# A change to a kernel

A Trainium2 kernel in raw Bass. Each change is traced through the code before it is run; then its result is given, and at the end why.

## The inputs

From the reference program:

~~~python
kernel_name = 'mk_gnn_resnorm_d1_gnn_r16_c835c6'
~~~

The reference program's inputs, by name, type and shape:

~~~text
x: float32 [6250, 256]
src: int32 [100000]
dst: int32 [100000]
edge_attr_32: float32 [100000, 32]
edge_type_3: int32 [100000]
L0_gnn_weights: float32 [3, 3, 256, 256]
L0_gnn_roots: float32 [3, 256, 256]
L0_gnn_biases: float32 [3, 256]
L0_gnn_edge_w: float32 [32, 256]
L0_gnn_edge_b: float32 [256]
~~~

## The kernel

This version passes the check below. Parts that the changes do not touch are left out, as marked.

~~~python
# ... lines 1 to 11 stand in the diff
    spans = [(int(tile(128 * k - 32, -1)) if k else 0, min(782, int(tile(128 * (k + 1), 1)) + 1)) for k in range(49)]
# ... lines 13 to 25 stand in the diff
    import numpy as np
    _, place, spans, blocks, starts, first = plan()
# ... lines 28 to 36 stand in the diff
                if j < spans[k][0]:
                    limits[1, j] = min(limits[1, j], 128 * k - 32)
                else:
                    limits[0, j] = max(limits[0, j], 128 * (k + 1))
    return np.ascontiguousarray(limits.reshape(2, 7, 128).transpose(2, 0, 1))
def gnn_program(nc, x_in, src, dst, edge_attr, edge_type, weights, roots, biases, edge_w, edge_b,
                src_t, dst_t, typ_t, head, head7, head4, due, out):
    F32, F32R, BF16, I32 = mybir.dt.float32, mybir.dt.float32r, mybir.dt.bfloat16, mybir.dt.int32
    ALU = mybir.AluOpType
    ACT = mybir.ActivationFunctionType
    AX = mybir.AxisListType
    DVE = mybir.EngineType.DVE
    N, E, D, R, L = 6250, 100000, 256, 3, 3
    NT = 782
    LAST = E - 128 * (NT - 1)
    NP = NT // 2
    CH = 7
    CL = NT - 128 * (CH - 1)
# ... lines 55 to 57 left out
    NB = 49
    NLAST = N - 128 * (NB - 1)
    NG = NQ = 196
    XR, SR, TR, AR = 12, 8, 3, 6
    XB, XT, TB = 4, 2, 4
    PAD = 1000000
    BR = 196
# ... lines 65 to 68 left out
    attr_t = nc.dram_tensor("attr_t", (NG, 64, 512), F32).ap()
# ... lines 70 to 72 left out
    order, _, _, blocks, starts, first = plan()
    def rows(k):
        return 128 if blocks[k] < NB - 1 else NLAST
    def tiles_of(g):
        return 4 if g < NG - 1 else NT - 4 * (NG - 1)
# ... lines 78 to 81 left out
    with ctx:
        def sb(name, shape, dt=F32):
            return ctx.enter_context(nc.sbuf_tensor(name, shape, dt))
        def sem(name):
            return ctx.enter_context(nc.semaphore(name))
        def sems(name, n):
            return [sem(f"{name}{i}") for i in range(n)]
        acc = sb("acc", [128, 2, ACC])
        accf = acc[:, :, :].rearrange("p h k -> p (h k)")
        idx = sb("idx", [128, NT], I32)
        kr = sb("kr", [128, NT], BF16)
        lo = sb("lo", [128, NT])
        hb = sb("hb", [128, NT], BF16)
        xg = sb("xg", [128, XR, D])
        S = sb("S", [128, SR, WK])
        at = sb("at", [128, TR, 512], F32R)
        hs = sb("hs", [128, 3, 4, 64])
# ... lines 99 to 108 left out
        brow = sb("brow", [128, BR], I32)
# ... lines 110 to 117 left out
        xblk = sb("xblk", [128, XB, D])
        xT = sb("xT", [128, XT, D])
        t = sb("t", [128, TB, D])
        x0b = lo[:, 0:2 * D].rearrange("p (i d) -> p i d", i=2)
# ... lines 122 to 127 left out
        p_dst, p_typ, p_head = (accf[:, P0 + NT * i:P0 + NT * (i + 1)].bitcast(I32) for i in range(3))
        p_off = accf[:, P0 + 3 * NT:P0 + 4 * NT]
        p_out = accf[:, P0 + 2 * NT:P0 + 3 * NT]
        p_ew = accf[:, P0 + 4 * NT:P0 + 4 * NT + D]
        p_high = accf[:, P0 + 4 * NT + D:P0 + 4 * NT + 2 * D]
        HZ = (128 * R * NB + 128) // 2 * D // 128
        reach = [min(p for p in range(NG) if first[order[p]] <= k < first[order[p]] + 4) for k in range(NB)]
# ... lines 135 to 139 left out
        assert early == [0, 1, 2, 3] + list(range(early[4], NB)) and len(clear_step) == len(later)
        assert all(P0 >= 384 * 4 and P0 + 4 * NT + 2 * D <= 384 * early[4] for k in early)
        assert [clear_step[q] for q in sorted(clear_step)] == later
        assert all(q < 2 * reach[k] for q, k in clear_step.items())
# ... lines 144 to 147 left out
        bank = [ctx.enter_context(nc.psum_tensor(f"bank{i}", [128, 512], F32)) for i in range(8)]
        pE = bank[0:2]
        pA = bank[2:4]
        pT = bank[4]
        pH = bank[5]
        steps_of = bank[5][:, 0:148]
        pD = bank[6:8]
        s_cst, s_id, s_zc, s_one, s_ez = (sem(n) for n in ("s_cst", "s_id", "s_zc", "s_one", "s_ez"))
        s_src, s_dst, s_typ, s_ew, s_due = (sem(n) for n in ("s_src", "s_dst", "s_typ", "s_eww", "s_due"))
        s_hd, s_br = sem("s_hd"), sem("s_br")
        s_pf, s_pt, s_pc, s_wsb = (sem(n) for n in ("s_pf", "s_pt", "s_pc", "s_wsb"))
        s_ch = sem("s_ch")
        s_z0 = sem("s_z0")
        s_flag = sem("s_flag")
        s_g = sems("s_g", XR)
        s_e, s_m, s_r, s_S, s_sc, s_acc = (sem(n) for n in ("s_e", "s_m", "s_r", "s_S", "s_sc", "s_acc"))
        s_an = sems("s_an", 3)
        s_hi, s_lo, s_tr, s_atc = sem("s_hi"), sem("s_lo"), sem("s_tr"), sem("s_atc")
        s_ao = sems("s_ao", TR)
        s_at = sems("s_at", TR)
        s_oh, s_ob, s_cn, s_cm, s_inv, s_df = (sem(n) for n in (
            "s_oh", "s_ob", "s_cn", "s_cm", "s_inv", "s_df"))
        s_w = sem("s_w")
        s_xl = sems("s_xl", XB)
        s_x0 = sems("s_x0", 2)
        s_xt, s_xc, s_d0, s_d1, s_f0, s_f1, s_nm, s_z = (sem(n) for n in (
            "s_xt", "s_xc", "s_d0", "s_d1", "s_f0", "s_f1", "s_nm", "s_z"))
# ... lines 175 to 180 stand in the diff
                     "pe": ("tensor", 1), "dve": ("vector", 1)}
        s_gen = {p: sem(f"s_gen_{p}") for p in producers}
        s_turn = {p: sem(f"s_turn_{p}") for p in ("sync", "gpsimd", "scalar", "tensor", "vector")}
        block = ctx.enter_context(nc.Block())
# ... lines 185 to 205 stand in the diff
        def slot(l, j):
            return 4 * ((l * NQ + j // 4) % (SR // 4)) + j % 4
        end = starts[-1] + 16
        G_x, G_sum = xg[:, 0, :], xg[:, 3, :]
        G_w, G_at = xg[0:33, 1, :], xg[0:33, 2, 0:128]
        G_eq, G_eqb, G_tri = xg[:, 4, 0:128], xg[:, 4, 128:256], xg[:, 5, 0:128]
        G_h = xg[:, 6:9, :]
        G_key, G_lo, G_hb, G_bef, G_ok, G_row, G_dump = (xg[:, 9, c:c + 1] for c in range(7))
        G_inv = xg[:, 9, 8:11]
        G_src, G_dst, G_node, G_hi, G_typ = (xg[:, 9, c:c + 1].bitcast(I32) for c in range(12, 17))
        G_one = xg[:, 5, 128:256].bitcast(BF16)[:, 0:147]
        G_an = hs[:, 0, 0, 0:32]
        G_T = t[:, 0:4, :].rearrange("p a (b c) -> p (a b) c", c=128)
        G_t, G_x0, G_xb = xT[:, 0, :], xT[:, 1, :], xblk[:, 0, :]
        G_pk, G_pc = bank[0][:, 256:384], pH[:, 0:147]
        def start_steps():
            return [
                ("load", lambda e, i: e.dma_start(G_w[0:32, :], edge_w)),
# ... lines 224 to 245 left out
        def edge_steps(l, n):
            steps = [
                ("load", lambda e, i: e.dma_start(G_an[0:n, :], edge_attr[bass.ds(i * 128, n), :])),
                ("pe", lambda e, i: e.transpose(pT[0:32, 0:128], G_an, ident[:, :])),
                ("act", lambda e, i: e.activation(G_at[0:32, :], pT[0:32, 0:128], ACT.Copy)),
                ("pe", lambda e, i: e.matmul(pE[0][:, 0:256], G_at, G_w, start=True, stop=True)),
# ... lines 252 to 258 left out
                ("dve", lambda e, i: e.scalar_tensor_tensor(G_hb, G_hi, 3.0, G_typ, ALU.mult, ALU.add)),
                (f"swdge{l}", lambda e, i: e.indirect_dma_start(
                    out=G_x, out_offset=None, in_=xs[l],
                    in_offset=bass.IndirectOffsetOnAxis(ap=G_src, axis=0))),
                ("dve", lambda e, i: e.tensor_tensor(G_x, G_x, pE[0][:, 0:256], ALU.mult)),
                ("act", lambda e, i: e.activation(G_x, G_x, ACT.Relu)),
                ("dve", lambda e, i: e.scalar_tensor_tensor(G_key, G_hb, 128.0, G_lo, ALU.mult, ALU.subtract)),
                ("dve", lambda e, i: e.tensor_scalar(G_key, G_key, 0.5, None, ALU.add)),
# ... lines 267 to 270 left out
                ("dve", lambda e, i: e.tensor_reduce(G_bef, G_eqb, AX.X, ALU.add)),
# ... lines 272 to 275 left out
                ("dve", lambda e, i: e.tensor_tensor(G_row, G_row, G_dump, ALU.add)),
# ... lines 277 to 279 left out
                (f"swdge{l}", lambda e, i: e.indirect_dma_start(
                    out=sums, out_offset=bass.IndirectOffsetOnAxis(ap=G_dst, axis=0), in_=G_sum, in_offset=None,
                    compute_op=ALU.add, oob_is_err=True)),
            ]
            if l == 0:
                steps += [
                    ("dve", lambda e, i: e.tensor_scalar(oh_a[:, 0, :], iota[:, 1:129], G_lo, 0.5, ALU.add,
# ... lines 287 to 289 left out
                    ("dve", lambda e, i: e.tensor_tensor(inv[:, :], inv[:, :], G_pc, ALU.add)),
# ... lines 291 to 304 left out
        def mix_all(e, n):
            for m in range(4):
                for h in range(2):
                    ins = e.matmul(pD[m // 2][0:n, 256 * (m % 2):256 * (m % 2) + 256], G_T[:, 2 * m + h, 0:n],
                                   W[:, 2 * ((m - 1) % 4) + h, :], start=(h == 0), stop=(h == 1))
            return ins
        def node_steps(l, n):
            tt = G_t[0:n, :]
            steps = [
# ... lines 314 to 325 left out
                ("dve", lambda e, i: e.tensor_tensor(tt, pD[0][0:n, 0:256], bias[0:n, :], ALU.add)),
            ] + [
                ("dve", lambda e, i, m=m: e.scalar_tensor_tensor(
                    tt, pD[m // 2][0:n, 256 * (m % 2):256 * (m % 2) + 256], G_inv[0:n, m - 1:m], tt,
                    ALU.mult, ALU.add)) for m in (1, 2, 3)
            ] + [
                ("dve", lambda e, i: e.scalar_tensor_tensor(tt, tt, 0.0, G_xb[0:n, :], ALU.max, ALU.add)),
            ]
            if l == L - 1:
                b, m, d, r = bst[0:n, 0, :], mv[0:n, 0, :], sd[0:n, 0, :], rs[0:n, 0, :]
                steps += [
                    ("load", lambda e, i: e.dma_start(G_x0[0:n, :], x_in[bass.ds(i * 128, n), :])),
                    ("dve", lambda e, i: e.tensor_tensor(tt, tt, G_x0[0:n, :], ALU.add)),
# ... lines 339 to 345 left out
        def general(eng, name):
            done = dict.fromkeys(producers, 0)
            last = [None]
            def phase(steps, i0=0, times=1):
# ... lines 350 to 358 left out
                            step(eng, i).then_inc(s_gen[p], producers[p][1])
                        prev = (p, now[p] + turn * per[p])
                mine = any(producers[p][0] == name for p, _ in steps)
                if producers[steps[0][0]][0] == name and last[0]:
                    eng.wait_ge(s_gen[last[0]], done[last[0]])
                if mine and times == 1:
                    issue(i0, 0)
                elif mine:
                    with eng.Fori(i0, i0 + times) as i:
                        issue(i, i - i0)
                for p in producers:
                    done[p] += times * per[p]
                last[0] = steps[-1][0]
            if name == "sync":
                eng.wait_ge(s_z0, 2)
                eng.wait_ge(s_pc, 3)
                eng.wait_ge(s_atc, 1)
# ... lines 376 to 382 stand in the diff
                phase(edge_steps(l, 128))
                phase(edge_steps(l, 128), 1, NT - 2)
                phase([("dve", lambda e, i: e.memset(G_node, PAD))])
                phase(edge_steps(l, LAST), NT - 1)
                if l == 0:
                    phase(count_steps())
                phase(node_steps(l, 128), 0, NB - 1)
                phase(node_steps(l, NLAST), NB - 1)
            if name == "sync":
                eng.wait_ge(s_gen["load"], done["load"])
                for l in range(L):
                    eng.wait_ge(s_gen[f"swdge{l}"], done[f"swdge{l}"])
        def both(eng, name, fast):
            eng.wait_ge(s_flag, 2)
            late = eng.value_load(flag[0:1, 0:1], min_val=0, max_val=128 * 128 * CH + 128 * CH)
            with eng.If(late == 0):
                fast()
            with eng.Else():
                general(eng, name)
        @block.sync
        def _(eng):
            eng.dma_start(idx[:, :], src_t).then_inc(s_src, 16)
            eng.dma_start(p_dst, dst_t).then_inc(s_dst, 16)
            eng.dma_start(p_head, head[0:1, 0:NT].broadcast_to([128, NT])).then_inc(s_hd, 16)
            eng.dma_start(p_typ, typ_t).then_inc(s_typ, 16)
            def load_weights(l):
                if l:
                    eng.wait_ge(s_rd, NB * l)
                for i in range(R):
                    eng.dma_start(W[:, 2 * i:2 * i + 2, :],
                                  weights[l, i].rearrange("(h p) o -> p h o", p=128)).then_inc(s_w, 16)
                eng.dma_start(W[:, 6:8, :], roots[l].rearrange("(h p) o -> p h o", p=128)).then_inc(s_w, 16)
                eng.dma_start(bias[:, :], biases[l:l + 1, :].broadcast_to([128, D])).then_inc(s_w, 16)
# ... lines 416 to 427 stand in the diff
                eng.dma_start(attr_t[g, :, 0:w], at[0:64, g % TR, 0:w].bitcast(F32)).then_inc(s_ao[g % TR], 16)
            def reload_attr(l, g):
                G = l * NG + g
                eng.wait_ge(s_e, l * NP + 2 * max(0, g - TR + 1))
                w = 128 * tiles_of(g)
                eng.dma_start(at[0:64, G % TR, 0:w].bitcast(F32), attr_t[g, :, 0:w]).then_inc(s_at[G % TR], 16)
            def load_x(l, k):
                K, n = NB * l + k, rows(k)
                if K >= XB:
                    eng.wait_ge(s_rd, K - XB + 1)
                eng.dma_start(xblk[0:n, K % XB, :], xs[l][128 * blocks[k]:128 * blocks[k] + n, :]).then_inc(s_xl[K % XB], 16)
            def load_x0(k):
                n = rows(k)
                if k >= 2:
                    eng.wait_ge(s_ax, k - 1)
                eng.dma_start(x0b[0:n, k % 2, :], x_in[128 * blocks[k]:128 * blocks[k] + n, :]).then_inc(s_x0[k % 2], 16)
            def store(l, k):
                K, n = NB * l + k, rows(k)
                if l < L - 1:
                    eng.wait_ge(s_rd, K + 1)
                else:
                    eng.wait_ge(s_no, k + 1)
                eng.dma_start(xs[l + 1][128 * blocks[k]:128 * blocks[k] + n, :], t[0:n, K % TB, :]).then_inc(s_xo[K % TB], 16)
            for g in range(3):
                load_attr(g)
            def fast():
                for l in range(L):
                    late = (13, 9, 15)[l]
                    for q in range(-4, end):
                        if l == 0 and q % 2 == 0:
                            if 3 <= q // 2 + 4 < NG:
                                load_attr(q // 2 + 4)
                            if 0 <= q // 2 < NG:
                                keep_attr(q // 2)
                        if l and q % 2 == 0 and q // 2 + 2 < NG:
                            reload_attr(l, q // 2 + 2)
                        if q == 0:
# ... lines 465 to 468 left out
                            for k in range(XB):
                                load_x(l, k)
                            if l == L - 1:
                                load_x0(0)
                                load_x0(1)
                        if q == 8 and l:
                            load_weights(l)
                        for k in starting(q, 8 if l else 12):
                            if k + XB < NB:
                                load_x(l, k + XB)
                        for k in starting(q, 9):
                            if l == L - 1 and k + 2 < NB:
                                load_x0(k + 2)
                        for k in starting(q, late):
                            store(l, k)
                    if l == 0:
                        for i in range(TR):
                            eng.wait_ge(s_ao[i], 16 * uses(1, i, TR, NG))
                for i in range(TB):
                    eng.wait_ge(s_xo[i], 16 * uses(L, i, TB, NB))
            both(eng, "sync", fast)
        @block.gpsimd
# ... lines 491 to 496 stand in the diff
                              base=0, pattern=[[-1, 128]], channel_multiplier=1).then_inc(s_id, 1)
            eng.iota(iota[:, :], [[1, 148]], base=-1, channel_multiplier=0,
                     allow_small_or_imprecise_dtypes=True).then_inc(s_cst, 1)
            eng.memset(ones[:, :], 1.0).then_inc(s_cst, 1)
            eng.memset(mask[:, :], HIGH).then_inc(s_cst, 1)
            eng.memset(eps[:, :], 1e-5).then_inc(s_cst, 1)
            eng.memset(diff[:, :], 0.0).then_inc(s_df, 1)
            for i, (fill, b) in enumerate(((0.5, 0), (-0.5, 1), (0.5, -127))):
                eng.wait_ge(s_df, i + 1)
                eng.affine_select(out=diff[:, :], in_=diff[:, :], compare_op=ALU.not_equal, fill=fill,
                                  base=b, pattern=[[-1, 128]], channel_multiplier=1).then_inc(s_df, 1)
            def gather(l, j):
                n = l * NT + j
                if n >= XR:
                    eng.wait_ge(s_sc, 2 * ((n - XR) // 2 + 1))
                eng.indirect_dma_start(
                    out=xg[:, n % XR, :], out_offset=None, in_=xs[l],
                    in_offset=bass.IndirectOffsetOnAxis(ap=idx[:, tile(j):tile(j) + 1], axis=0)).then_inc(s_g[n % XR], 16)
# ... lines 515 to 517 left out
            def fast():
                for l in range(L):
                    if l:
                        for i in range(TB):
                            eng.wait_ge(s_xo[i], 16 * uses(l, i, TB, NB))
                    for j in range(0 if l else XR, NT):
                        gather(l, j)
            both(eng, "gpsimd", fast)
        @block.scalar
        def _(eng):
            eng.dma_start(base[:, :], head7).then_inc(s_due, 16)
            eng.dma_start(duet[:, :, :], due).then_inc(s_due, 16)
            eng.dma_start(brow[:, :], head4).then_inc(s_br, 16)
            eng.wait_ge(s_ez, 1)
            for i in range(2):
                eng.dma_start(p_ew[32 * i:32 * i + 32, :], edge_w).then_inc(s_ew, 16)
            eng.dma_start(p_ew[64:65, :], edge_b.rearrange("(a n) -> a n", a=1)).then_inc(s_ew, 16)
            def clear(a, b):
# ... lines 536 to 542 stand in the diff
                eng.wait_ge(s_tr, g + 1)
                if g >= TR:
                    eng.wait_ge(s_e, 2 * (g - TR + 1))
                    eng.wait_ge(s_ao[g % TR], 16 * (g // TR))
                eng.activation(at[0:64, g % TR, 0:w], pT[0:64, 0:w], ACT.Copy).then_inc(s_atc, 1)
            eng.wait_ge(s_zc, 1)
            clear(0, 384 * 4)
            high(0)
            clear(384 * early[4], ACC)
            attr_copy(0)
            def root(k):
                par, n = k % 2, rows(k)
                eng.wait_ge(s_st, k + 1)
                eng.activation(sd[0:n, par, :], mv[0:n, par, 1:2], ACT.Sqrt, bias=eps[0:n, :]).then_inc(s_sq, 1)
            def norm(k):
                K, par, n = NB * (L - 1) + k, k % 2, rows(k)
                eng.wait_ge(s_nm, k + 1)
                eng.activation(t[0:n, K % TB, :], t[0:n, K % TB, :], ACT.Identity, scale=rs[0:n, par, :],
                               bias=nm[0:n, par, :]).then_inc(s_no, 1)
            def fast():
                for l in range(L):
                    for q in range(-6, end):
                        Q = l * NP + q
                        if 0 <= q < NP:
# ... lines 567 to 569 left out
                        if l == 0 and q % 2 == 0 and 1 <= (q + 2) // 2 < NG:
                            attr_copy((q + 2) // 2)
                        for k in [k for k in range(NB) if q == turn_step(k) + 1]:
                            K, n = NB * l + k, rows(k)
                            eng.wait_ge(s_xt, K + 1)
                            if K >= XT:
                                eng.wait_ge(s_d0, K - XT + 1)
                            eng.activation(xT[:, K % XT, :].rearrange("p (h n) -> p h n", h=2)[:, :, 0:n],
                                           pT[:, 0:256].rearrange("p (h n) -> p h n", h=2)[:, :, 0:n],
                                           ACT.Copy).then_inc(s_xc, 1)
                        if l == 0 and q % 2 == 0 and 1 <= (q + 6) // 2 < NG:
                            high((q + 6) // 2)
                        if l == 0 and 0 <= q + 1 < NP:
                            for j in (2 * q + 2, 2 * q + 3):
                                if j == 0:
                                    eng.wait_ge(s_pc, 2)
                                if j >= AR:
                                    eng.wait_ge(s_sc, j - AR + 1)
# ... lines 588 to 591 left out
                        if l < L - 1:
                            for k in starting(q, 5 if l else 7):
                                eng.wait_ge(s_d1, NB * l + k + 1)
# ... lines 595 to 604 left out
        def _(eng):
# ... lines 606 to 611 left out
            def attr_turn(g):
                eng.wait_ge(s_lo, g + 1)
                eng.wait_ge(s_atc, g)
                eng.wait_ge(s_xc, turned[0])
                for i in range(tiles_of(g)):
                    last = eng.transpose(pT[0:64, 128 * i:128 * i + 128], hs[:, g % 3, i, :], ident[:, :])
                last.then_inc(s_tr, 1)
# ... lines 619 to 621 left out
            def edge_weights(l, q):
                Q = l * NP + q
                g = q // 2
                sl, times = ring(l, g, TR, NG)
                if q % 2 == 0:
                    if l == 0:
                        eng.wait_ge(s_atc, g + 1)
                    else:
                        eng.wait_ge(s_at[sl], 16 * (times - uses(1, sl, TR, NG)))
# ... lines 631 to 635 left out
                for i in range(2):
                    c = 256 * (q % 2) + 128 * i
                    for p in range(2):
                        last = eng.matmul(pE[Q % 2][:, 256 * i:256 * i + 256], at[:, sl, c:c + 128],
                                          wsb[:, p, :], start=(p == 0), stop=(p == 1))
                last.then_inc(s_e, 1)
            def collect(l, q):
                V = l * NP + q
                eng.wait_ge(s_r, V + 1)
                if V >= 2:
                    eng.wait_ge(s_acc, 2 * (V - 1))
                eng.wait_ge(s_S, q // 2 + 1 + l * NQ)
                if l == 0:
                    eng.wait_ge(s_ob, q // 2 + 1)
                    eng.wait_ge(s_oh, 2 * V + 2)
                    for i in range(2):
                        eng.matmul(pA[V % 2][:, 384:384 + HW], oh_a[:, (2 * V + i) % AR, :],
                                   oh_b[:, slot(l, 2 * q + i), :], start=(i == 0), stop=(i == 1))
                for i in range(2):
                    n = 2 * V + i
                    for h in range(2):
                        last = eng.matmul(pA[V % 2][:, 192 * i + 96 * h:192 * i + 96 * h + 96],
                                          xg[:, n % XR, 128 * h:128 * h + 128], S[:, slot(l, 2 * q + i), :],
                                          start=True, stop=True)
# ... lines 660 to 666 stand in the diff
                    eng.wait_ge(s_inv, 2 * k - 1)
                eng.wait_ge(s_cn, min(NP, starts[k] - 1))
                eng.matmul(pA[V % 2][:, 400:403], diff[:, :], cnt[:, 3 * blocks[k]:3 * blocks[k] + 3],
                           start=True, stop=True).then_inc(s_cm, 1)
            def turn_x(l, k):
                K, n = NB * l + k, rows(k)
                eng.wait_ge(s_xl[K % XB], 16 * (K // XB + 1))
                if K:
                    eng.wait_ge(s_xc, K)
                if l == 0:
                    eng.wait_ge(s_atc, min(NG, turn_step(k) // 2 + 2))
                    turned[0] += 1
                for h in range(2):
                    last = eng.transpose(pT[:, 128 * h:128 * h + n], xblk[0:n, K % XB, 128 * h:128 * h + 128],
                                         ident[0:n, 0:n])
                last.then_inc(s_xt, 1)
            def mix(l, k, m):
# ... lines 684 to 689 stand in the diff
                if m == 0 and 0 < k < NB - 1:
                    eng.wait_ge(s_f0, K)
                if m == 0:
                    if k == 0:
                        eng.wait_ge(s_w, 80 * (l + 1))
                if m == 1:
                    eng.wait_ge(s_acc, l * NT + acc_by(k))
                if m == 2 and 0 < k < NB - 1:
                    eng.wait_ge(s_f1, K)
                for h in range(2):
                    r = m - 1
                    a = (acc[:, h, 384 * blocks[k] + r:384 * blocks[k] + r + 3 * (n - 1) + 1:3] if m
                         else xT[:, K % XT, 128 * h:128 * h + n])
# ... lines 703 to 708 stand in the diff
                    for q in range(-3, end):
                        if 0 <= q + 1 < NP:
                            edge_weights(l, q + 1)
                        if l == 0:
                            for k in starting(q, 1):
                                count(k)
                        if 0 <= q - 1 < NP:
                            collect(l, q - 1)
                        for k in range(NB):
                            for m in range(R + 1):
                                if q == mix_step(l, k, m):
                                    mix(l, k, m)
                        if l == 0 and q % 2 and 1 <= (q + 3) // 2 < NG:
                            attr_turn((q + 3) // 2)
                        for k in range(NB):
                            if q == turn_step(k):
                                turn_x(l, k)
            both(eng, "tensor", fast)
        @block.vector
        def _(eng):
# ... lines 729 to 733 left out
            def split(g):
                raw, high = hs[:, g % 3, :, 32:64], hs[:, g % 3, :, 0:32]
# ... lines 736 to 742 left out
            link(eng.scalar_tensor_tensor(p_out, p_off, float(1 - WN), p_off, ALU.add, ALU.mult))
            link(eng.tensor_reduce(bad[:, 0:1], p_out[:, 0:NT - 1], AX.X, ALU.max))
            link(eng.tensor_tensor(bad[0:LAST, 0:1], bad[0:LAST, 0:1], p_out[0:LAST, NT - 1:NT], ALU.max))
# ... lines 746 to 749 left out
            link(eng.tensor_reduce(bad[:, 1:2], duet[:, :, :].rearrange("p a c -> p (a c)"), AX.X, ALU.add))
            eng.sem_inc(s_pf, 1)
            eng.wait_ge(s_typ, 16)
            eng.scalar_tensor_tensor(kr[:, :], p_off, 3.0, p_typ, ALU.mult, ALU.add).then_inc(s_pc, 1)
# ... lines 754 to 761 left out
            eng.tensor_scalar(brow[:, :], brow[:, :], 3.0, None, ALU.mult).then_inc(s_flag, 1)
            eng.wait_ge(s_pt, 1)
            eng.tensor_copy(flag[:, :], bank[1][0:1, 510:511]).then_inc(s_flag, 1)
            link(eng.tensor_scalar(lo[:, :].bitcast(I32), p_dst, 127, None, ALU.bitwise_and))
            eng.tensor_scalar(lo[:, :], lo[:, :].bitcast(I32), -1.0, 0.5, ALU.mult, ALU.add).then_inc(s_pc, 1)
            link(eng.tensor_copy(steps_of, iota[:, :]))
            link(eng.tensor_scalar(p_dst, p_dst, 7, None, ALU.logical_shift_right))
            eng.scalar_tensor_tensor(hb[:, :], p_dst, 3.0, p_typ, ALU.mult, ALU.add).then_inc(s_pc, 1)
            eng.wait_ge(s_pc, 3)
            eng.wait_ge(s_wsb, 2)
            def selectors(l, q):
                j, w = 2 * q, min(4, NT - 2 * q)
                c = tile(j)
                at4 = slot(l, j)
                if l or j >= SR:
                    eng.wait_ge(s_sc, l * NT + (j - 4 if j >= SR else 0 if j else -2))
                eng.tensor_tensor(S[:, at4:at4 + w, :], steps_of[:, 1:WK + 1].unsqueeze(1).to_broadcast([128, w, WK]),
# ... lines 779 to 785 stand in the diff
                                      ALU.is_equal).then_inc(s_ob, 1)
            def add_sums(l, q, i):
                V = l * NP + q
                n = 2 * V + i
                if l == 0 and i == 0 and (q == 0 or cleared(q) > cleared(q - 1)):
                    eng.wait_ge(s_z0, cleared(q))
                eng.wait_ge(s_sc, 2 * V + 2)
                if n:
                    eng.wait_ge(s_acc, n)
                a = acc[:, :, bass.ds(bases.pop(2 * q + i), WK)]
                eng.tensor_tensor(a, a, pA[V % 2][:, 192 * i:192 * i + 192]
                                  .rearrange("p (h w) -> p h w", h=2), ALU.add).then_inc(s_acc, 1)
            def block_ops(l, k):
                K, n = NB * l + k, rows(k)
                i = K % TB
                tt = t[0:n, i, :]
                def wait_own():
                    eng.wait_ge(s_dc[i], steps[i])
                def op(ins):
                    steps[i] += 1
                    ins.then_inc(s_dc[i], 1)
                def mean(r):
                    m = r + 1
                    return eng.scalar_tensor_tensor(tt, products(k, m),
# ... lines 810 to 838 stand in the diff
                    if k >= 2:
                        eng.wait_ge(s_sq, k - 1)
                    eng.bn_aggr(mv[0:n, k % 2, :], bst[0:n, k % 2, :]).then_inc(s_st, 1)
                def pause():
                    pass
                def recip():
                    eng.wait_ge(s_sq, k + 1)
                    if k >= 2:
                        eng.wait_ge(s_no, k - 1)
                    op(eng.reciprocal(rs[0:n, k % 2, :], sd[0:n, k % 2, :]))
                def shift():
                    wait_own()
                    eng.wait_ge(s_st, k + 1)
# ... lines 852 to 862 stand in the diff
                                  ALU.add).then_inc(s_cn, 1)
            def count_ops(k, i):
                v = inv[:, 3 * blocks[k]:3 * blocks[k] + 3]
                if i == 0:
                    eng.wait_ge(s_cm, k + 1)
                    eng.tensor_scalar(v, pA[starts[k] % 2][:, 400:403], 1.0, None, ALU.max).then_inc(s_inv, 1)
                else:
                    eng.wait_ge(s_inv, 2 * k + 1)
                    eng.reciprocal(v, v).then_inc(s_inv, 1)
            steps = [0] * TB
            bases = {}
            def fast():
                for l in range(L):
                    todo = {}
                    for q in range(-6, end):
# ... lines 878 to 884 stand in the diff
                            bases.update({2 * q + i: v for i, v in enumerate(vals)})
                        if 0 <= q < NP:
                            for i in range(2):
                                n = 2 * Q + i
                                eng.wait_ge(s_g[n % XR], 16 * (n // XR + 1))
                            eng.wait_ge(s_e, Q + 1)
                            v = xg[:, (2 * Q) % XR:(2 * Q) % XR + 2, :]
                            eng.tensor_tensor(v, v, pE[Q % 2][:, :].rearrange("p (i d) -> p i d", i=2),
# ... lines 893 to 898 stand in the diff
                            selectors(l, q)
                        if l == 0 and q % 2 and 1 <= (q + 6) // 2 < NG:
                            split((q + 6) // 2)
                        for k in list(todo):
                            todo[k].pop(0)()
# ... lines 904 to 920 stand in the diff
def kernel(**inputs):
    import numpy as _np
    import concourse.bacc as _bacc
    from concourse import mybir as _mybir
    from concourse.bass_utils import run_bass_kernel_spmd as _run
    nc = _bacc.Bacc("TRN2", target_bir_lowering=False, num_devices=1)
    arrays, args = {}, []
    for name in _INS:
        a = _np.ascontiguousarray(inputs[name])
        arrays[f"in_{name}_dram"] = a
        args.append(nc.dram_tensor(f"in_{name}_dram", a.shape, _mybir.dt.from_np(a.dtype), kind="ExternalInput").ap())
    def given(name, a):
        a = _np.ascontiguousarray(a)
        arrays[f"in_{name}_dram"] = a
        args.append(nc.dram_tensor(f"in_{name}_dram", a.shape, _mybir.dt.from_np(a.dtype), kind="ExternalInput").ap())
    def turned(a, pad):
        a = _np.ascontiguousarray(a)
        full = _np.full((128 * 782,), pad, a.dtype)
        full[0:a.size] = a
        return full.reshape(782, 128).T
    head = _np.zeros((1, 896), _np.int32)
    head[0, 0:782] = _np.ascontiguousarray(inputs["dst"])[0::128]
    given("src_t", turned(inputs["src"], 0))
    given("dst_t", turned(inputs["dst"], 1000000))
# ... lines 945 to 951 stand in the diff
    r = _run(nc, [arrays], core_ids=[0])
    return r.results[0]["out_0_dram"]
~~~

## The check

Each version is built for the chip and then run in the instruction-level simulator with its race detector on. The run must end, and the outputs must be finite and agree with the reference within bounds. A version can fail by a data race, a semaphore race, a deadlock, NaN or inf, wrong values, a read of memory that it has not written, or a refusal by the build. The simulator fills memory that was never written with NaN and refuses most reads of bytes that still belong to an earlier tile.

## Change 1, to the kernel above

~~~diff
--- before.py
+++ after.py
@@ -1,11 +1,15 @@
 import concourse.bass as bass
 from concourse import mybir
 from contextlib import ExitStack
+def head_tile(g):
+    return 4 * g + 2 if g < 195 else 0
+def quad(j):
+    return (j - 2) // 4 if j >= 2 else 195
 def plan():
-    rest = [g for g in range(194) if not 13 <= g < 22]
+    rest = [g for g in range(195) if not 7 <= g < 22]
     order = [rest[i // 2] if i % 2 == 0 else rest[-1 - i // 2] for i in range(len(rest))]
-    order += list(range(13, 22)) + [194, 195]
-    place = [4 * order.index(j // 4) + j % 4 for j in range(782)]
+    order += list(range(7, 22)) + [195]
+    place = [4 * order.index(quad(j)) + j - head_tile(quad(j)) for j in range(782)]
     def tile(node, way):
         u = min(1.0, max(0.0, node / 6250.0)) ** 0.5
         return min(782.0, max(0.0, 781.25 * u + way * 6 * (100000 * u * (1 - u)) ** 0.5 / 128))
@@ -13,13 +17,13 @@
     ready = sorted((max(place[a:b]) // 2 + 3, k) for k, (a, b) in enumerate(spans))
     starts, last = [], -4
     for i, (q, k) in enumerate(ready):
-        q = max(q, last + (6 if last < 380 else 4 if q < 390 else 2))
+        q = max(q, last + 6)
         q += q % 2 if q < 390 else 0
         starts.append(q)
         last = q
     first = []
     for g in range(196):
-        near = [k for k in range(49) if tile(128 * (k + 1), 1) >= 4 * g]
+        near = [k for k in range(49) if tile(128 * (k + 1), 1) >= head_tile(g)]
         first.append(min(near[0] if near else 48, 45))
     return order, place, spans, [k for _, k in ready], starts, first
 def block_limits():
@@ -28,9 +32,9 @@
     limits = np.zeros((2, 7 * 128), np.float32)
     limits[1] = 1e9
     for j in range(782):
-        limits[0, j] = 128 * first[j // 4]
-        if first[j // 4] + 4 < 49:
-            limits[1, j] = 128 * (first[j // 4] + 4) - 32
+        limits[0, j] = 128 * first[quad(j)]
+        if first[quad(j)] + 4 < 49:
+            limits[1, j] = 128 * (first[quad(j)] + 4) - 32
     for k, q in zip(blocks, starts):
         for j in range(782):
             if place[j] >= 2 * (q - 2):
@@ -175,6 +179,7 @@
         s_rd, s_ax = sem("s_rd"), sem("s_ax")
         s_dc = sems("s_dc", TB)
         s_st, s_sq, s_no = sem("s_st"), sem("s_sq"), sem("s_no")
+        s_dm, s_d2, s_hz = sem("s_dm"), sem("s_d2"), sem("s_hz")
         s_xo = sems("s_xo", TB)
         producers = {"load": ("sync", 16), "swdge0": ("gpsimd", 16), "swdge1": ("gpsimd", 16),
                      "swdge2": ("gpsimd", 16), "pool": ("gpsimd", 1), "act": ("scalar", 1),
@@ -185,21 +190,22 @@
         def uses(l, i, depth, per):
             return len(range(i, l * per, depth))
         def tile(n):
-            return 4 * order[n // 4] + n % 4
+            return head_tile(order[n // 4]) + n % 4
+        short = order.index(quad(NT - 1))
+        def attrs(g):
+            return 16 * (g // 3 + 1) + (16 if g % 3 == short % 3 and g >= short else 0)
         def starting(q, lag):
             return [k for k in range(NB) if starts[k] + lag == q]
         def wide(l, k):
             return l == 0 and k < NB - 4 and starts[k + 1] - starts[k] >= 6
         def turn_step(k):
-            return starts[k] - (2 if k < NB - 2 else 4)
+            return starts[k] - (2 if k < NB - 1 else 8)
         def mix_step(l, k, m):
-            if k == NB - 2:
-                return starts[k] + (-1, 0, 1, 1)[m]
             if m == 0 and k == NB - 1:
-                return turn_step(k) + 2
+                return NP - 2
             return starts[k] + (2 * m if wide(l, k) else 1 + m)
         def products(k, m):
-            b = pD[m // 2] if k < NB - 1 else pE[m // 2]
+            b = pD[m // 2] if k < NB - 1 else (pT, pT, pE[0], pE[1])[m]
             return b[0:rows(k), 256 * (m % 2):256 * (m % 2) + 256]
         def acc_by(k):
             return min(NT, 2 * (starts[k] - 2))
@@ -376,7 +382,7 @@
                 for i in range(XR):
                     eng.wait_ge(s_g[i], 16)
                 for g in range(3):
-                    eng.wait_ge(s_an[g], 16)
+                    eng.wait_ge(s_an[g], attrs(g))
             phase(start_steps())
             for l in range(L):
                 phase(layer_steps(l))
@@ -416,12 +422,12 @@
             def load_attr(g):
                 if g >= 3:
                     eng.wait_ge(s_tr, g - 2)
-                if g < NG - 1:
-                    eng.dma_start(hs[:, g % 3, :, 32:64], edge_attr[512 * order[g]:512 * (order[g] + 1), :]
-                                  .rearrange("(j p) d -> p j d", p=128)).then_inc(s_an[g % 3], 16)
-                else:
-                    eng.dma_start(hs[:, g % 3, 0, 32:64], edge_attr[512 * g:512 * g + 128, :]).then_inc(s_an[g % 3], 16)
-                    eng.dma_start(hs[0:LAST, g % 3, 1, 32:64], edge_attr[128 * (NT - 1):E, :]).then_inc(s_an[g % 3], 16)
+                a, n = 128 * head_tile(order[g]), tiles_of(g) - (g == short)
+                if g == short:
+                    eng.wait_ge(s_hz, 1)
+                    eng.dma_start(hs[0:LAST, g % 3, 3, 32:64], edge_attr[128 * (NT - 1):E, :]).then_inc(s_an[g % 3], 16)
+                eng.dma_start(hs[:, g % 3, 0:n, 32:64], edge_attr[a:a + 128 * n, :]
+                              .rearrange("(j p) d -> p j d", p=128)).then_inc(s_an[g % 3], 16)
             def keep_attr(g):
                 w = 128 * tiles_of(g)
                 eng.wait_ge(s_atc, g + 1)
@@ -491,6 +497,7 @@
         def _(eng):
             eng.memset(p_ew, 0.0).then_inc(s_ez, 1)
             eng.memset(zcol[:, :], 0.0).then_inc(s_zc, 1)
+            eng.memset(hs[:, short % 3, 3, 32:64], 0.0).then_inc(s_hz, 1)
             eng.memset(ident[:, :], 0.0).then_inc(s_id, 1)
             eng.wait_ge(s_id, 1)
             eng.affine_select(out=ident[:, :], in_=ident[:, :], compare_op=ALU.not_equal, fill=1.0,
@@ -536,7 +543,7 @@
                 eng.activation(acc[:, :, a:b], zcol[:, 0:1].unsqueeze(2).to_broadcast([128, 2, b - a]),
                                ACT.Copy).then_inc(s_z0, 1)
             def high(g):
-                eng.wait_ge(s_an[g % 3], 16 * (g // 3 + 1) + (16 if g == NG - 1 else 0))
+                eng.wait_ge(s_an[g % 3], attrs(g))
                 eng.activation(hs[:, g % 3, :, 0:32].bitcast(F32R), hs[:, g % 3, :, 32:64], ACT.Copy).then_inc(s_hi, 1)
             def attr_copy(g):
                 w = 128 * tiles_of(g)
@@ -660,7 +667,7 @@
                     last.then_inc(s_sc, 1)
             def count(k):
                 V = starts[k]
-                eng.wait_ge(s_acc, min(NT, 2 * (V - 1)))
+                eng.wait_ge(s_acc, min(NT - 2, 2 * (V - 1)))
                 if k == 0:
                     eng.wait_ge(s_df, 4)
                 else:
@@ -684,6 +691,8 @@
                 K, n = NB * l + k, rows(k)
                 o = products(k, m)
                 if k == NB - 1 and m == 0:
+                    eng.wait_ge(s_atc, NG)
+                if k == NB - 1 and m == 2:
                     eng.wait_ge(s_m, (l + 1) * NP)
                 if m == 0:
                     eng.wait_ge(s_xc, K + 1)
@@ -703,6 +712,8 @@
                     last = eng.matmul(o, a, W[:, 2 * (r % 4) + h, :], start=(h == 0), stop=(h == 1))
                 if m % 2:
                     last.then_inc(pair_done[m // 2], 1)
+                elif k == NB - 1:
+                    last.then_inc(s_d2 if m else s_dm, 1)
             pair_done = [s_d0, s_d1]
             def fast():
                 for l in range(L):
@@ -779,7 +790,7 @@
                                   kr[:, c:c + w].unsqueeze(2).to_broadcast([128, w, WK]),
                                   ALU.is_equal).then_inc(s_S, 1)
                 if l == 0:
-                    f = 3 * first[c // 4]
+                    f = 3 * first[quad(c)]
                     eng.tensor_tensor(oh_b[:, at4:at4 + w, :],
                                       steps_of[:, 1 + f:1 + f + HW].unsqueeze(1).to_broadcast([128, w, HW]),
                                       hb[:, c:c + w].unsqueeze(2).to_broadcast([128, w, HW]),
@@ -810,29 +821,49 @@
                                                     inv[0:n, 3 * blocks[k] + r:3 * blocks[k] + r + 1],
                                                     tt, ALU.mult, ALU.add)
                 def first():
-                    eng.wait_ge(s_d0, K + 1)
+                    if k < NB - 1:
+                        eng.wait_ge(s_d0, K + 1)
+                    else:
+                        eng.wait_ge(s_dm, l + 1)
                     eng.wait_ge(s_xo[i], 16 * (K // TB))
                     op(eng.tensor_tensor(tt, products(k, 0), bias[0:n, :], ALU.add))
                 def mean0():
                     wait_own()
+                    if k == NB - 1:
+                        eng.wait_ge(s_d0, K + 1)
                     eng.wait_ge(s_inv, 2 * min(K + 1, NB))
                     mean(0).then_inc(s_f0, 1)
                 def mean1():
                     eng.wait_ge(s_f0, K + 1)
-                    eng.wait_ge(s_d1, K + 1)
+                    if k < NB - 1:
+                        eng.wait_ge(s_d1, K + 1)
+                    else:
+                        eng.wait_ge(s_d2, l + 1)
                     op(mean(1))
                 def mean2():
                     wait_own()
+                    if k == NB - 1:
+                        eng.wait_ge(s_d1, K + 1)
                     mean(2).then_inc(s_f1, 1)
                 def residual():
                     eng.wait_ge(s_f1, K + 1)
+                    if l == L - 1 and k == NB - 1:
+                        eng.wait_ge(s_ax, k + 1)
                     eng.scalar_tensor_tensor(tt, tt, 0.0, xblk[0:n, K % XB, :], ALU.max, ALU.add).then_inc(s_rd, 1)
                 def add_x():
                     eng.wait_ge(s_rd, K + 1)
                     eng.wait_ge(s_x0[k % 2], 16 * (k // 2 + 1))
                     eng.tensor_tensor(tt, tt, x0b[0:n, k % 2, :], ALU.add).then_inc(s_ax, 1)
+                def join():
+                    eng.wait_ge(s_xc, K + 1)
+                    eng.wait_ge(s_x0[k % 2], 16 * (k // 2 + 1))
+                    v = xblk[0:n, K % XB, :]
+                    eng.tensor_tensor(v, v, x0b[0:n, k % 2, :], ALU.add).then_inc(s_ax, 1)
                 def stats():
-                    eng.wait_ge(s_ax, k + 1)
+                    if k < NB - 1:
+                        eng.wait_ge(s_ax, k + 1)
+                    else:
+                        eng.wait_ge(s_rd, K + 1)
                     op(eng.bn_stats(bst[0:n, k % 2, :], tt))
                 def aggr():
                     wait_own()
@@ -852,11 +883,15 @@
                     eng.scalar_tensor_tensor(nm[0:n, k % 2, :], mv[0:n, k % 2, 0:1], -1.0, rs[0:n, k % 2, :],
                                              ALU.mult, ALU.mult).then_inc(s_nm, 1)
                 ops = [first, mean0, mean1, mean2, residual]
+                if k == NB - 1 and l < L - 1:
+                    return [first], [mean0, mean1, mean2, residual]
+                if k == NB - 1:
+                    return [join, first], [mean0, mean1, mean2, residual, stats, aggr, recip, shift]
                 if wide(l, k):
                     return [o for f in ops for o in (f, pause)]
                 return ops if l < L - 1 else ops + [add_x, stats, aggr, pause, recip, shift]
             def add_counts(q):
-                f = 3 * first[tile(2 * q) // 4]
+                f = 3 * first[quad(tile(2 * q))]
                 eng.wait_ge(s_cn, q)
                 eng.wait_ge(s_cm, sum(p - 1 <= q for p in starts))
                 eng.tensor_tensor(cnt[:, f:f + HW], cnt[:, f:f + HW], pA[q % 2][:, 384:384 + HW],
@@ -878,7 +913,7 @@
                         Q = l * NP + q
                         if 0 <= q < NP and q % 2 == 0:
                             w, c = min(4, NT - 2 * q), tile(2 * q)
-                            row, c = 32 * (c // BR), c % BR
+                            row, c = 32 * ((c + 2) // BR), (c + 2) % BR
                             _, vals = nc.values_load_multi_w_load_instructions(
                                 brow[row:row + 1, c:c + w], engines=[DVE], min_val=0, max_val=R * (N - 1),
                                 skip_runtime_bounds_check_because="three times a node's number")
@@ -893,6 +928,13 @@
                                               ALU.mult).then_inc(s_m, 1)
                         if q == 2 and l:
                             eng.wait_ge(s_z, NB * l)
+                        if q == NP:
+                            assert not todo
+                            early_ops, final_ops = block_ops(l, NB - 1)
+                            for f in early_ops:
+                                f()
+                        if q == NP + 1 and l == 0:
+                            add_counts(q - 2)
                         if 0 <= q - 2 < NP:
                             add_sums(l, q - 2, 0)
                         if 0 <= q < NP and q % 2 == 0:
@@ -904,17 +946,23 @@
                             if not todo[k]:
                                 del todo[k]
                         for k in range(NB):
-                            if q == starts[k] + (2 if l == 0 or k != NB - 2 else 0):
+                            if q == starts[k] + 2 and k < NB - 1:
                                 todo[k] = block_ops(l, k)
                         if l == 0:
                             for i, lag in ((0, 2), (1, 3)):
                                 for k in starting(q, lag):
-                                    count_ops(k, i)
-                            if 0 <= q - 2 < NP:
+                                    if k < NB - 1:
+                                        count_ops(k, i)
+                            if 0 <= q - 2 < NP - 1:
                                 add_counts(q - 2)
                         if 0 <= q - 2 < NP:
                             add_sums(l, q - 2, 1)
-                assert not todo
+                        if q == NP + 1:
+                            if l == 0:
+                                count_ops(NB - 1, 0)
+                                count_ops(NB - 1, 1)
+                            for f in final_ops:
+                                f()
             both(eng, "vector", fast)
 _INS = ["x", "src", "dst", "edge_attr_32", "edge_type_3", "L0_gnn_weights", "L0_gnn_roots", "L0_gnn_biases",
         "L0_gnn_edge_w", "L0_gnn_edge_b"]
@@ -945,7 +993,7 @@
     given("typ_t", turned(inputs["edge_type_3"], 0))
     given("head", head)
     given("head7", head.reshape(7, 128).T)
-    given("head4", _np.repeat(head[0, 0:784].reshape(4, 196), 32, axis=0))
+    given("head4", _np.repeat(_np.concatenate([head[0, 894:896], head[0, 0:782]]).reshape(4, 196), 32, axis=0))
     given("due", block_limits())
     out = nc.dram_tensor("out_0_dram", (6250, 256), _mybir.dt.float32, kind="ExternalOutput").ap()
     gnn_program(nc, *args, out)
~~~

### Trace

1. Hunks in order.
- `head_tile`, `quad`: groups become tiles 4g+2..4g+5; group 195 is tiles 0, 1; group 194 is tiles 778..781.
- `plan`: `order`, `place`, spacing `last + 6`, `first`; `block_limits` uses `quad`.
- New semaphores `s_dm`, `s_d2`, `s_hz`.
- `tile`, `short`, `attrs`, `turn_step`, `mix_step`, `products` (last block into `pT`, `pT`, `pE[0]`, `pE[1]`).
- `general` and `high` wait `attrs(g)` on `s_an`.
- `load_attr`: ring position `short` gets two DMAs into `hs`; gpsimd memset of `hs[:, short % 3, 3, 32:64]`.
- `count`: `s_acc` cap `NT - 2` (bank `pA`).
- `mix`: waits `s_atc`, `s_m`; increments `s_dm`, `s_d2`.
- `selectors`, `add_counts`: `first[quad(...)]`.
- `block_ops`: per-product waits, `join` on `xblk`, two op lists.
- Vector `fast`: `brow` index shifted by 2, last block run at `q == NP` and `NP + 1`.
- `head4` shifted by 2.

2. Order and indices. `rest` has 195 − 15 = 180 entries; `order` starts 0, 194, 1, 193. `quad(781)` = 779 // 4 = 194, so `short` = 1. Position 195 holds group 195, two tiles, matching `tiles_of(195)` = 782 − 780 = 2. For `brow`: tile 2 gives column 4, row 0; tile 778 gives 780, row 96, columns 192..195; tile 0 gives columns 2..3. `head4` entry c+2 holds `head[c]`, 2 + 782 = 784 = 4 × 196, and no group of four crosses a row. The indices agree.

3. `s_an` counts and `hs`. Position 1 loads `LAST` = 100000 − 99968 = 32 rows into tile 3, then n = 3 tiles from row 128 × 778 = 99584 to 99968. `attrs(0)` = 16, `attrs(1)` = 32, `attrs(2)` = 16, `attrs(4)` = 48; slot 1 receives 32, then 48. Position 4 is issued only after `s_tr >= 2`, so `attrs(1)` is met by exactly two DMAs. Are rows 32..127 of tile 3 written before `high(1)`? The memset writes them, the DMA waits `s_hz`, `high(1)` waits that DMA's full count. Position 195 (slot 0) reads tiles 2, 3 left by position 192, which are written bytes. Closed.

4. `starts`. Block 48 has span end 782 and includes group 194 down through the late positions; block 0 includes tiles 0, 1 at place 781, so its ready value is 781 // 2 + 3 = 393 and `blocks[48]` = 0, `rows(48)` = 128. Groups 7..21 sit at positions 180..194, ready values 2p + 4 = 364..392. With `tile(node, 1)`: block 1 ends at tile 164 (group 40), block 2 at tile 200; their lower ends are about 92 (group 22) and 141. The spans of blocks 1 onward therefore stay in `rest`. Group 22 is `rest[7]`; group 40 is `rest[25]`, position 50. The latest position in `rest` is 179, ready 362, middle groups near 104 (tiles near 420, blocks near 13..15). Several blocks become ready near 362; with spacing 6 the chain moves later. Blocks touching the middle: half-width of `tile` there is 6 × 158 / 128 ≈ 7 tiles; block 14 spans about 407..441, groups 101..109.

5. The `assert not todo` at q = 391. `rest[i]` = i + 15; the middle is `rest[89]`, `rest[90]` = groups 104, 105 at positions 178, 179. Block k covers 781.25 × sqrt(128k / 6250) = 111.8 √k. Spans in groups: block 13 from 391 to 426 (97..105), ready 362; block 14 ready 362; block 15 from 422 (group 105), ready 362; block 12 up to 411 (group 102, position 174), ready 351; block 16 from 436 (group 108, position 173), ready 350. The chain before: blocks 17 (from 450, group 112, ready 334), 11 (to 395, group 98, ready 335), 18 (group 115 or 116, about 320), 10 (to 379, group 94, 319). Starts then run about 334, 340, 350, 356, 362, 368, 374. An earlier backlog: each upper block advances about 3 groups, 12 steps, and lower blocks add one per 16 or more; near the start upper blocks advance 2 groups, 8 steps, with few lower ones, so the average stays above 6. `starts[47]` ≈ 374; its ops begin at 377 and take at most 11 steps, so `todo` is empty by 391. `starts[48]` = 393, `end` = 409. The asserts on `early` and `clear_step` depend on left-out lines.

6. Bank 4 with the last block. `turn_step(48)` = 385: `turn_x` writes `pT`, scalar copies at 386 and raises `s_xc` to K+1. `mix(l,48,0)` at 389 waits `s_xc >= K + 1` and `s_atc >= NG`. The last `attr_turn(195)` is at q = 387, `attr_copy(195)` at scalar q = 388, needing `s_tr` 196, `s_e` 386 and `s_ao[0]` from `keep_attr(192)`; none needs tensor step 389. So bank 4 is free. `first` reads `pT[0:256]` after `s_dm`. Can `mix` m = 1 (step 395, `wide` false) write `pT[256:512]` during that read? It waits `s_acc >= l*NT + acc_by(48)` = +782; `first` is issued on vector at q = 391, ahead of `add_sums(390, 1)` at q = 392, whose completion increment meets the wait. The Trainium skill, page PSUM, states the vector queue is strict FIFO. `mean0` reads after `s_d0`; the next layer's first `turn_x` follows the gather chain through `s_xo`, `s_rd`. Closed.

7. Banks 0, 1. m = 2 writes `pE[0]` after `s_m >= (l+1)*NP`, the last product read. `mean1` reads `pE[0]` after `s_d2`, while m = 3 writes `pE[1]`, a different bank; `mean2` waits `s_d1`. The guard of the next layer's `edge_weights` against these reads is left out (lines 631 to 635).

8. `count(48)` at tensor q = 394 writes `pA[393 % 2 = 1][400:403]`. Last users of `pA[1]` are q = 389: `add_sums(389, ·)` raise `s_acc` to 780 = NT − 2; `add_counts(389)` gives `s_cn` 390, and the wait is min(391, 392) = 391. `add_counts(390)` is now issued once, at vector q = 392, waiting `s_cm >= sum(p - 1 <= 390)` = 48, since 392 > 390. No cycle. `add_sums(390)` reads `pA[0]`. `s_inv >= 95` is long met; `count_ops(48, ·)` bring it to 98 before `mean0` waits 98.

9. `join`, last layer. It writes `xblk[K % 4]` after `s_xc >= K + 1`, which follows the transposes and `s_xl`. `s_x0[0]` 16 × 25 is exact. `s_ax` reaches 49 after 48 `add_x`; `residual` waits 49, `stats` waits `s_rd`. max(tt,0) + xb + x0 is unchanged. Both operands are fp32 SBUF at partition 0. `first` waits `s_xo[K % 4]` from `store(l, 44)`, issued earlier. `store(l,48)` at 406, 402, 408 lies inside `end`. `xT[K % 2]` copy waits `s_d0 >= K - 1`, met near 372. Scalar `root` and `norm` placement is left out; vector `recip` waits `s_sq`.

10. Late flag. Padding 1000000 now sits at position 1; `bad` handles tile 781 by tile index with `0:LAST`. Window construction is left out.

11. No fault follows from the printed lines. The riskiest new access is m = 1 writing bank 4 against `first`'s read, closed by `eng.wait_ge(s_acc, l * NT + acc_by(k))`. A pass is forecast.

Verdict before the run: it passes the check (chance of passing: 66 in 100).

### Result

The version failed with a data race.

~~~text
PsumBankConflict: PSUM bank conflict (core 0): Activation READ(bank4) and the earlier PE WRITE(bank4) both use PSUM bank 4, partitions 0-31, and nothing orders them: the earlier instruction is PE instruction #5170 and engine Activation is only synchronized with PE instructions through #5168.
Prior Instruction I-27330 :  PE Matmult out=[dt.float32@bank4_set+128:[[512, 128], [1, 128]]] in=[dt.float32@ident_set:[[128, 128], [1, 128]], dt.float32@xblk_set+128:[[1024, 128], [1, 128]]] start_tensor_calc=True stop_tensor_calc=True is_transpose=True tile_size=(128, 128) tile_position=(0, 0)  update:S[s_xt]++1
Current Instruction I-16133 : ACT Activation wait:S[s_ao2]>=1024 out=[dt.float32r@at_set+1024:[[1536, 64], [1, 512]]] in=[dt.float32@bank4_set:[[512, 64], [1, 512]], 0, 1, 0] func=ActivationFunctionType.Copy  update:S[s_atc]++1
~~~

## Trying a fix

The message sets `attr_copy(194)` (`s_ao2` at 1024 = 16 × 64, slot 2 of `at`) against the `h = 1` transpose of `turn_x(0, 48)`, `xblk` slot 0. Both use bank 4. The change gives block 48, with `starts[48]` = 393, `turn_step` = `starts[k] - 8` = 385, which is odd. At q = 385 the tensor engine first issues `attr_turn(194)`, then `turn_x`. That waits `s_atc >= 385 // 2 + 2` = 194, the copies of groups 0 to 193 only, so it may overwrite group 194 before its copy. At an even step the newest group is q / 2 + 1, and the formula was exact. The repair has to make the wait 195 and leave even steps alone: round the halved step up. This keeps the chosen turn step. The only printed wait with this halving is this one; `attr_turn` guards the reverse order through `turned[0]`.

~~~diff
--- before.py
+++ after.py
@@ -682,5 +682,5 @@
                     eng.wait_ge(s_xc, K)
                 if l == 0:
-                    eng.wait_ge(s_atc, min(NG, turn_step(k) // 2 + 2))
+                    eng.wait_ge(s_atc, min(NG, (turn_step(k) + 1) // 2 + 2))
                     turned[0] += 1
                 for h in range(2):
~~~

`turn_x(0, 48)` now waits for 195 copies, so group 194 is read before bank 4 is overwritten. No cycle appears: `attr_turn(194)` precedes the wait, `edge_weights` of 386 is already issued, and the scalar engine issues `attr_copy(194)` before block 48's copy at 386. Even steps keep their counts. The remaining risk is a hidden fault, chiefly the left-out guard of the next layer's `edge_weights` against `mean1` and `mean2` reading `pE`. A pass is more likely than not. Chance of passing: 77 in 100.

The patched version failed with a data race.

~~~text
PsumBankConflict: PSUM bank conflict (core 0): DVE READ(bank2) and the earlier PE WRITE(bank2) both use PSUM bank 2, partitions 0-31, and nothing orders them: the earlier instruction is PE instruction #5226 and engine DVE is only synchronized with PE instructions through #5220. Two engines may not access one 2048-byte PSUM bank within the same 32-partition quadrant at the same time, reads included and whether or not their bytes overlap (here partitions 0-127 on PE and 0-127 on DVE): the bank is one single-ported RAM per partition and the hardware does not arbitrate. On trn2 the NEFF runs to completion and NRT reports TRAINIUM_NC_ERROR_TYPE_PSUM_COLLISION (NRT_EXEC_COMPLETED_WITH_ERR, code 1004), a colliding read can return corrupted data and a colliding Activation or DVE write is mostly dropped; measured for every pairing of a PE write, an Activation read or write and a DVE read or write in one block, clean across quadrants and across banks. Order the two with a semaphore wait, or put them on different banks. (neuron-cc's scheduler fences such pairs, in a pass concourse does not run;
~~~

### A second try, on top of the first

The first fault is gone: the tensor engine now runs past #5170, and a second fault that it hid shows. Bank 2 is `pA[0]`. Counting the printed matmuls on from #5170 makes #5220 the last of `collect(0, 389)` and #5226 the last of `collect(0, 390)`, at q = 391. The vector read is `add_counts(390)`. The change issues it at `q == NP + 1` in front of `add_sums(390, 0)`, whereas every other `add_counts` comes behind the `add_sums` of its step. It waits only `s_cn` and `s_cm`. The wait `s_sc >= 2 * V + 2` that orders the bank's matmuls stands in `add_sums`, so the newest one that holds is from step 389. The early call needs that wait itself: all 2 × `NP` = 782 collected tiles. Added there, it leaves the chosen order alone.

~~~diff
--- before.py
+++ after.py
@@ -935,4 +935,5 @@
                                 f()
                         if q == NP + 1 and l == 0:
+                            eng.wait_ge(s_sc, 2 * NP)
                             add_counts(q - 2)
                         if 0 <= q - 2 < NP:
~~~

The count 782 is reached by `collect(0, 390)`, whose waits need only earlier vector work, and `add_sums(390, 0)` waits for the same count directly afterwards, so no cycle is added. `count(48)` writes bank 3 and still waits for 391 on `s_cn`. The last block's reads of banks 4, 0 and 1 have their own waits. Remaining risk: the left-out guard of the next layer's `edge_weights`, and the last layer's left-out scalar steps. Chance of passing: 80 in 100.

The patched version passed the check.

Both waits cure their faults: each orders a bank's new access after the old one. The second try's run shows no bank conflict left, though the version was not run on a chip. Nothing of the change is undone; only the racing overlaps go, and `add_sums(390, 0)` awaited 782 anyway. Its forecast says `collect(0, 390)` has "waits [that] need only earlier vector work"; it also waits `s_r` and `s_oh`, whose increments are left out. No other place to mend shows.

## Why change 1 failed

The rule for bank 4 comes from the code: the wait in `turn_x` covers the latest `attr_turn` only for an even step, or from step 388 on, where it reaches `NG`. The same wait stands in the passing kernel, where even turn steps and that cap protected it.

The rule for bank 2 is that a vector read needs a wait, its own or an earlier one on its engine, that covers the matmuls that fill the bank. `s_cn` and `s_cm` count other work; `add_counts` has no such wait of its own. Before the change the call stood behind `add_sums` of the same step, whose `s_sc` wait covered it.

A chip would be harmed (not run): columns 0:256 of the attributes can be overwritten before they are copied, and the Trainium skill, page PSUM, states that two engines on one bank and quadrant at once raise a collision error and that a colliding read can return wrong data. The same holds for the early `add_counts`, which can also read the bank before the new counts are in it.

The trace in hindsight. Step 6 wrote "`turn_step(48)` = 385: `turn_x` writes `pT`, scalar copies at 386" and then tested only whether `mix` and the reads behind it may use the bank. Its "So bank 4 is free" holds for `mix` at 389, but the step assumed that `turn_x`'s own wait still held at the moved step.

Step 8 checked `add_counts(390)` only for a cycle and not for the bank that it reads. Moved ahead of `add_sums(390, 0)`, it had no wait on `collect(0, 390)`.

Step 11's "No fault follows from the printed lines" is false, since `turn_step`, `turn_x`, `attr_turn`, `add_counts` and the wait in `add_sums` are all printed. It also ranked the wrong access as riskiest. Step 4 misplaced node block 48: its groups 192 to 194 sit at positions 5, 3 and 1, not at late positions, which did not bear on either fault.

To carry over. When a change moves the step at which an unchanged routine runs, recompute that routine's own wait values at the new step. Check in particular whether a formula such as `step // 2 + 2` assumed an even step against the other users of the same PSUM bank. When a call moves ahead of another on its engine, check whether it relied on a wait that the other one made.
